# Embedding lookup, pairwise feature dot products and a three-layer top network

A Trainium2 kernel in raw Bass, and a series of changes to it. Each change is traced through the code, then its result is given.

The kernel looks up 26 embeddings for 512 samples. Eleven tables go through one-hot matmuls, with each table split into a high part rounded by ScalarE and a low remainder subtracted by VectorE; the other fifteen are gathered by Pool into `rows_sb`, a ring of three tile slots, and transposed on TensorE. All features meet in `xt`. For each of four 128-sample tiles TensorE forms the pairwise products in `ps_gram`, VectorE, joined by ScalarE on the last tile, packs the triangle into `z`, and three dense layers follow. Each engine runs its own instruction stream, and every hand-over between streams is a semaphore count, as is the order between dependent instructions within VectorE's or ScalarE's own stream.

## The inputs

The reference program's inputs, by name, type and shape:

~~~text
r_dense_features: float32 [512, 128]
ids: int32 [512, 26]
tbl_0: float32 [1250, 128]
tbl_1: float32 [1250, 128]
tbl_2: float32 [12500, 128]
tbl_3: float32 [1000, 128]
tbl_4: float32 [1000, 128]
tbl_5: float32 [1250, 128]
tbl_6: float32 [125000, 128]
tbl_7: float32 [1250, 128]
tbl_8: float32 [1000, 128]
tbl_9: float32 [1250, 128]
tbl_10: float32 [1000, 128]
tbl_11: float32 [1000, 128]
tbl_12: float32 [1250, 128]
tbl_13: float32 [12500, 128]
tbl_14: float32 [1000, 128]
tbl_15: float32 [1250, 128]
tbl_16: float32 [12500, 128]
tbl_17: float32 [1000, 128]
tbl_18: float32 [12500, 128]
tbl_19: float32 [1000, 128]
tbl_20: float32 [1000, 128]
tbl_21: float32 [12500, 128]
tbl_22: float32 [12500, 128]
tbl_23: float32 [12500, 128]
tbl_24: float32 [1000, 128]
tbl_25: float32 [1000, 128]
W_top1: float32 [607, 512]
b_top1: float32 [512]
W_top2: float32 [512, 256]
b_top2: float32 [256]
W_top3: float32 [256, 1]
~~~

## The kernel

This version passes the check below.

~~~python
from contextlib import ExitStack
import numpy as np
import concourse.bass as bass
from concourse import mybir
ALU = mybir.AluOpType
ACT = mybir.ActivationFunctionType
F32 = mybir.dt.float32
F32R = mybir.dt.float32r
BF16 = mybir.dt.bfloat16
I32 = mybir.dt.int32
I16 = mybir.dt.int16
P = 128
B = 512
D = 128
F = 26
N = F + 1
NPAD = 32
RUN = 4
TILES = B // P
BANK = 512
H1, H2 = 512, 256
M1, M2 = H1 // P, H2 // P
ONEHOT_TABLES = [4, 10, 11, 19, 20, 24, 25, 3, 8, 14, 0]
VP = 125
CHUNKS = [8] * 10 + [10]
CH = max(CHUNKS)
SIZES = sorted(set(CHUNKS))
FIRST_COLUMN = {c: sum(x + 1 for x in SIZES if x < c) for c in SIZES}
ROW_COLUMNS = sum(c + 1 for c in SIZES)
BEFORE_TABLE = [sum(c - 1 for c in CHUNKS[:h]) for h in range(len(CHUNKS))]
VP_A = VP // 16 * 16
NOH = len(ONEHOT_TABLES)
TABLE_RING = 4
WORK_RING = 2
ROWS_RING = 3
GATHERED = [f for f in range(F) if f not in ONEHOT_TABLES]
SOURCES = [f + 1 for f in GATHERED]
GROUPS = [(t, SOURCES[i:i + 4]) for t in range(TILES) for i in range(0, len(SOURCES), 4)]
GROUPS[-1:] = [(TILES - 1, GROUPS[-1][1][:-1]), (TILES - 1, GROUPS[-1][1][-1:])]
AFTER_LOOKUP = [[], [], [0], [], [1], [2], [], [3], [4], [], [5]]
IN_GRAM = [6, 7]
BEFORE_GRAM = [[], [10, 11]]
AT_END = [[8, 9], [12]]
LAST = [13, 14, 15, 16]
ORDER = sum(AFTER_LOOKUP, []) + IN_GRAM
for _t in range(TILES - 2):
    ORDER += BEFORE_GRAM[_t] + AT_END[_t]
ORDER += LAST
assert ORDER == list(range(len(GROUPS)))
GROUPS_UP_TO = [sum(t <= tile for t, _ in GROUPS) for tile in range(TILES)]
WARM_UP = 14
PACED_FROM = 7
HIGH, LOW = PARTS = range(2)
TRI = 3
TRIANGLE = []
_at = 0
for _i in range(0, N, TRI):
    TRIANGLE.append((_i, N - 1 - _i, _at))
    _at += TRI * (N - 1 - _i)
ZC = -(-_at // P)
ZUSED = _at
FIRST_COPIES = sum(at < P for _, _, at in TRIANGLE)
FIRST_ROWS = FIRST_COPIES * TRI
BY_VECTOR = len(TRIANGLE) - 2
def runs(features):
    out = []
    for slot, n in enumerate(features):
        if out and out[-1][1] + out[-1][2] == n:
            out[-1][2] += 1
        else:
            out.append([slot, n, 1])
    return out
def packed_w1(w1):
    first_row = [D + sum(N - 1 - a for a in range(i)) for i in range(N)]
    packed = np.zeros((ZC * P, H1), w1.dtype)
    for i, length, at in TRIANGLE:
        for u in range(TRI):
            left = N - 1 - (i + u)
            packed[at + u * length:at + u * length + left] = w1[first_row[i + u]:first_row[i + u] + left]
    chunks = list(packed.reshape(ZC, P, H1)) + [w1[0:D], w1[w1.shape[0] - D:]]
    return np.ascontiguousarray(np.stack(chunks, axis=1))
def build(nc, dense_by_column, ids, ids_by_table, tables, w1, w2, columns, identity, table_rows, out):
    with ExitStack() as ctx:
        def sb(name, shape, dt):
            return ctx.enter_context(nc.sbuf_tensor(name, shape, dt))
        def sem(name):
            return ctx.enter_context(nc.semaphore(name))
        ident_sb = sb("ident_sb", [P, P], F32)
        row_id = sb("row_id", [P, ROW_COLUMNS], F32)
        distance = sb("distance", [VP, B], F32)
        ident = ident_sb[:, :]
        zeros = sb("zeros", [P, BANK], BF16)
        ids_sb = sb("ids_sb", [P, TILES, F], I32)
        dense_sb = sb("dense_sb", [D, B], F32)
        rows_sb = sb("rows_sb", [P, ROWS_RING, len(GATHERED), D], F32)
        xt = sb("xt", [P, B // RUN, N, RUN], F32)
        table_sb = sb("table_sb", [VP, TABLE_RING, CH * D], F32)
        parts_sb = [sb(f"part{i}_sb", [VP, WORK_RING, CH * D], F32R) for i in PARTS]
        idrow = sb("idrow", [P, TABLE_RING, B], I16)
        onehot = sb("onehot", [VP, WORK_RING, CH, B], F32R)
        unread = sb("unread", [P, 256], F32)
        zz = sb("zz", [P, N + 1, NPAD], F32)
        z = sb("z", [P, ZC * P], F32)
        zt = sb("zt", [P, 2, ZC, P], F32)
        h1 = sb("h1", [P, 2, M1, P], F32)
        h2 = sb("h2", [P, TILES, M2, P], F32)
        w1_sb = sb("w1_sb", [P, ZC + 2, H1], F32)
        w1d = sb("w1d", [P, H1], F32)
        w2_sb = sb("w2_sb", [P, M1, H2], F32)
        columns_sb = sb("columns_sb", [P, M1 + 2 * M2], F32)
        b1_sb = columns_sb[:, 0:M1]
        b2_sb = columns_sb[:, M1:M1 + M2]
        w3_sb = columns_sb[:, M1 + M2:M1 + 2 * M2]
        y_sb = sb("y_sb", [P, P], F32)
        def bank(name, banks=1):
            return ctx.enter_context(nc.psum_tensor(name, [P, banks, BANK], F32))
        ps_a = bank("ps_a", 2)
        ps_rows = bank("ps_rows", 2)
        ps_gram = bank("ps_gram", 2)
        ps_z = bank("ps_z")
        ps_h2 = bank("ps_h2")
        SPB = NPAD // 2
        ids_landed = sem("ids_landed")
        ident_landed = sem("ident_landed")
        row_id_landed = sem("row_id_landed")
        dense_landed = sem("dense_landed")
        w1_landed = sem("w1_landed")
        layers_landed = sem("layers_landed")
        idrow_landed = [sem(f"idrow_landed{i}") for i in range(TABLE_RING)]
        table_landed = [sem(f"table_landed{i}") for i in range(TABLE_RING)]
        group_landed = [sem(f"group_landed{g}") for g in range(len(GROUPS))]
        unread_written = sem("unread_written")
        zeros_ready = sem("zeros_ready")
        gram_zeroed = sem("gram_zeroed")
        w1d_summed = sem("w1d_summed")
        onehot_ready = sem("onehot_ready")
        last_onehot_ready = sem("last_onehot_ready")
        dense_copied = sem("dense_copied")
        distance_ready = sem("distance_ready")
        part_ready = [sem(f"part{i}_ready") for i in PARTS]
        lookup_done = sem("lookup_done")
        lookup_copied = sem("lookup_copied")
        group_turned = sem("group_turned")
        group_copied = sem("group_copied")
        gram_done = sem("gram_done")
        blocks_turned = sem("blocks_turned")
        first_chunk_packed = sem("first_chunk_packed")
        triangle_packed = sem("triangle_packed")
        z_turned = sem("z_turned")
        z_copied = sem("z_copied")
        h1_done = sem("h1_done")
        h1_low_ready = sem("h1_low_ready")
        h1_high_ready = sem("h1_high_ready")
        h2_done = sem("h2_done")
        h2_ready = sem("h2_ready")
        y_done = sem("y_done")
        y_copied = sem("y_copied")
        stored = sem("stored")
        def diagonal(i, length):
            flat, step = zz[:, :, :].rearrange("p m n -> p (m n)"), NPAD + 1
            first = i * step + 1
            return flat[:, first:first + TRI * step].rearrange("p (r l) -> p r l", r=TRI)[:, :, 0:length]
        def z_bank(t, c):
            return ps_rows[:, 0, :] if t == TILES - 1 and c == 0 else ps_z[:, 0, :]
        def h2_block(t, m):
            return ps_rows[:, 1, 0:P] if t == TILES - 1 and m == M2 - 1 else ps_h2[:, 0, m * P:(m + 1) * P]
        def y_row(t):
            return ps_h2[NPAD * t:NPAD * t + 1, 0, H2:H2 + P]
        block = ctx.enter_context(nc.Block())
        @block.sync
        def _(sp):
            def load_table(h):
                s, f = h % TABLE_RING, ONEHOT_TABLES[h]
                if h >= TABLE_RING:
                    sp.wait_ge(lookup_done, h - TABLE_RING + 1)
                sp.dma_start(idrow[:, s, :], ids_by_table[h:h + 1, :].to_broadcast([P, B])).then_inc(idrow_landed[s], 16)
                n = CHUNKS[h] * D
                rows = tables[f].rearrange("(p c) d -> p (c d)", c=CHUNKS[h])
                sp.dma_start(table_sb[0:VP_A, s, 0:n], rows[0:VP_A, :]).then_inc(table_landed[s], 16)
                sp.dma_start(table_sb[VP_A:VP, s, 0:n], rows[VP_A:VP, :]).then_inc(table_landed[s], 16)
            sp.dma_start(ids_sb[:, :, :], ids).then_inc(ids_landed, 16)
            for h in range(NOH):
                load_table(h)
            sp.dma_start(w1_sb[:, :, :], w1).then_inc(w1_landed, 16)
            sp.dma_start(w2_sb[:, :, :], w2).then_inc(layers_landed, 16)
            sp.dma_start(columns_sb[:, :], columns).then_inc(layers_landed, 16)
            sp.wait_ge(y_copied, TILES)
            sp.dma_start(out.rearrange("(t p) o -> t (o p)", p=P), y_sb[0:P:NPAD, :]).then_inc(stored, 16)
            sp.wait_ge(stored, 16)
        @block.gpsimd
        def _(pool):
            paced = 0
            pool.wait_ge(ids_landed, 16)
            for g, (t, features) in enumerate(GROUPS):
                if t >= ROWS_RING and t != GROUPS[g - 1][0]:
                    pool.wait_ge(group_turned, GROUPS_UP_TO[t - ROWS_RING])
                for n in features:
                    f = n - 1
                    pool.indirect_dma_start(
                        rows_sb[:, t % ROWS_RING, GATHERED.index(f), :], None, tables[f],
                        bass.IndirectOffsetOnAxis(ids_sb[:, t, f:f + 1], 0),
                    ).then_inc(group_landed[g], 16)
                    if g >= PACED_FROM:
                        if paced:
                            pool.wait_ge(unread_written, paced)
                        paced += 1
                        pool.memset(unread[:, :], 0.0).then_inc(unread_written, 1)
        @block.tensor
        def _(pe):
            def lookup(h):
                w, chunks = h % WORK_RING, CHUNKS[h]
                if h >= 2:
                    pe.wait_ge(lookup_copied, h - 1)
                for part in PARTS:
                    pe.wait_ge(part_ready[part], h + 1)
                    for c in range(chunks):
                        if part == HIGH and c < chunks - 1:
                            pe.wait_ge(onehot_ready, BEFORE_TABLE[h] + c + 1)
                        elif part == HIGH:
                            pe.wait_ge(last_onehot_ready, h + 1)
                        last = pe.matmul(ps_a[:, h % 2, :], parts_sb[part][:, w, c * D:(c + 1) * D],
                                         onehot[:, w, c, :], start=(part == HIGH and c == 0),
                                         stop=(part == LOW and c == chunks - 1))
                last.then_inc(lookup_done, 1)
            def turn_group(g):
                t, features = GROUPS[g]
                if g >= 2:
                    pe.wait_ge(group_copied, g - 1)
                if g == 0:
                    pe.wait_ge(ident_landed, 16)
                pe.wait_ge(group_landed[g], 16 * len(features))
                for slot, n in enumerate(features):
                    last = pe.transpose(ps_rows[:, g % 2, slot * P:(slot + 1) * P],
                                        rows_sb[:, t % ROWS_RING, GATHERED.index(n - 1), :], ident)
                last.then_inc(group_turned, 1)
            def gram(t, half):
                if half == 0:
                    pe.wait_ge(group_copied, GROUPS_UP_TO[t])
                    pe.wait_ge(lookup_copied, NOH)
                    if t == 0:
                        pe.wait_ge(dense_copied, 1)
                        pe.wait_ge(gram_zeroed, 1)
                    else:
                        pe.wait_ge(blocks_turned, t)
                for s in range(SPB):
                    for j in range(P // NPAD):
                        b = t * P + j * NPAD + half * SPB + s
                        x = xt[:, b // RUN, :, b % RUN]
                        last = pe.matmul(ps_gram[j * NPAD:j * NPAD + N, half, s * N:(s + 1) * N], x, x,
                                         start=True, stop=True)
                if half == 1:
                    last.then_inc(gram_done, 1)
            def turn_z(t, chunks):
                if t < TILES - 1:
                    pe.wait_ge(triangle_packed, t + 1)
                elif 0 in chunks:
                    pe.wait_ge(first_chunk_packed, 1)
                else:
                    pe.wait_ge(triangle_packed, t + 2)
                if t:
                    pe.wait_ge(z_copied, t)
                for c in chunks:
                    last = pe.transpose(z_bank(t, c)[:, c * P:(c + 1) * P], z[:, c * P:(c + 1) * P], ident)
                last.then_inc(z_turned, 1)
            def layer1_dense(t):
                if t == 0:
                    pe.wait_ge(w1d_summed, 1)
                    pe.wait_ge(lookup_copied, NOH)
                else:
                    pe.wait_ge(h1_low_ready, t)
                    pe.wait_ge(h1_high_ready, t)
                for m in range(M1):
                    pe.matmul(ps_a[:, m // 2, (m % 2) * P:(m % 2 + 1) * P], w1d[:, m * P:(m + 1) * P],
                              dense_sb[:, t * P:(t + 1) * P], start=(m % 2 == 0), stop=False, skip_group_check=True)
            def layer1_pairs(t, k, chunks=range(ZC)):
                if k == 0:
                    if t == 0:
                        pe.wait_ge(w1_landed, 16)
                    pe.wait_ge(z_copied, t + 1 + (t == TILES - 1 and ZC - 1 in chunks))
                for m in range(2 * k, 2 * k + 2):
                    for c in chunks:
                        last = pe.matmul(ps_a[:, k, (m % 2) * P:(m % 2 + 1) * P], w1_sb[:, c, m * P:(m + 1) * P],
                                         zt[:, t % 2, c, :], start=False, stop=(c == ZC - 1), skip_group_check=True)
                if ZC - 1 in chunks:
                    last.then_inc(h1_done, 1)
            def layer2(t, half):
                if half == 0:
                    pe.wait_ge(layers_landed, 32)
                    if t:
                        pe.wait_ge(h2_ready, M2 * t)
                pe.wait_ge(h1_high_ready if half else h1_low_ready, t + 1)
                for k in range(half * M1 // 2, (half + 1) * M1 // 2):
                    for m in range(M2):
                        last = pe.matmul(ps_h2[:, 0, m * P:(m + 1) * P], w2_sb[:, k, m * P:(m + 1) * P], h1[:, t % 2, k, :],
                                         start=(k == 0 and m == 0), stop=(k == M1 - 1), skip_group_check=True)
                if half:
                    last.then_inc(h2_done, 1)
            def layer2_last():
                t = TILES - 1
                pe.wait_ge(y_copied, t)
                for half, ready in enumerate((h1_low_ready, h1_high_ready)):
                    pe.wait_ge(ready, t + 1)
                    for m in range(M2):
                        for k in range(half * M1 // 2, (half + 1) * M1 // 2):
                            last = pe.matmul(h2_block(t, m), w2_sb[:, k, m * P:(m + 1) * P], h1[:, t % 2, k, :],
                                             start=(k == 0), stop=(k == M1 - 1))
                        if half:
                            last.then_inc(h2_done, 1)
            def layer3(tiles):
                for k in range(M2):
                    if tiles[-1] == TILES - 1:
                        pe.wait_ge(h2_ready, M2 * (TILES - 1) + k + 1)
                    elif k == 0:
                        pe.wait_ge(h2_ready, M2 * (tiles[-1] + 1))
                    for t in tiles:
                        last = pe.matmul(y_row(t), w3_sb[:, k:k + 1], h2[:, t, k, :],
                                         start=(k == 0), stop=(k == M2 - 1))
                last.then_inc(y_done, 1)
            pe.wait_ge(zeros_ready, 1)
            for _ in range(WARM_UP):
                pe.matmul(ps_z[:, 0, :], zeros[:, 0:P], zeros[:, :], start=True, stop=True)
            for h in range(NOH):
                lookup(h)
                for g in AFTER_LOOKUP[h]:
                    turn_group(g)
            for half in range(2):
                gram(0, half)
                turn_group(IN_GRAM[half])
            layer1_dense(0)
            turn_z(0, range(ZC))
            for k in range(2):
                layer1_pairs(0, k)
            for t in range(TILES - 2):
                for g in BEFORE_GRAM[t]:
                    turn_group(g)
                for half in range(2):
                    gram(t + 1, half)
                    layer2(t, half)
                for g in AT_END[t]:
                    turn_group(g)
                layer1_dense(t + 1)
                turn_z(t + 1, range(ZC))
                for k in range(2):
                    layer1_pairs(t + 1, k)
            t = TILES - 2
            for g in LAST[:-1]:
                turn_group(g)
            layer2(t, 0)
            turn_group(LAST[-1])
            layer2(t, 1)
            t = TILES - 1
            for half in range(2):
                gram(t, half)
            layer1_dense(t)
            turn_z(t, range(1))
            layer3(range(TILES - 1))
            layer1_pairs(t, 0, range(1))
            turn_z(t, range(1, ZC))
            layer1_pairs(t, 1, range(1))
            layer1_pairs(t, 0, range(1, ZC))
            layer1_pairs(t, 1, range(1, ZC))
            layer2_last()
            layer3([t])
        @block.vector
        def _(dve):
            dve.memset(zeros[:, :], 0.0).then_inc(zeros_ready, 1)
            dve.memset(ps_gram[:, :, 0:SPB * N], 0.0).then_inc(gram_zeroed, 1)
            dve.wait_ge(row_id_landed, 16)
            def prepare_lookup(h):
                s, w = h % TABLE_RING, h % WORK_RING
                dve.wait_ge(idrow_landed[s], 16 * (h // TABLE_RING + 1))
                if h >= WORK_RING:
                    dve.wait_ge(lookup_done, h - WORK_RING + 1)
                first, n = FIRST_COLUMN[CHUNKS[h]], CHUNKS[h] * D
                for c in range(CHUNKS[h] - 1):
                    dve.tensor_scalar(onehot[:, w, c, :], idrow[0:VP, s, :],
                                      row_id[0:VP, first + c:first + c + 1], None, ALU.is_equal).then_inc(onehot_ready, 1)
                dve.wait_ge(part_ready[HIGH], h + 1)
                dve.tensor_tensor(parts_sb[LOW][:, w, 0:n], table_sb[:, s, 0:n], parts_sb[HIGH][:, w, 0:n].bitcast(F32),
                                  ALU.subtract).then_inc(part_ready[LOW], 1)
            for h in range(NOH):
                prepare_lookup(h)
            dve.memset(z[:, ZUSED:], 0.0)
            dve.wait_ge(w1_landed, 16)
            dve.tensor_tensor(w1d[:, :], w1_sb[:, ZC, :], w1_sb[:, ZC + 1, :], ALU.add).then_inc(w1d_summed, 1)
            for t in range(TILES):
                dve.wait_ge(gram_done, t + 1)
                if t:
                    dve.wait_ge(triangle_packed, t)
                blocks = ps_gram[:, :, 0:SPB * N].rearrange("p k (s m) -> p m k s", m=N)
                if t < TILES - 1:
                    dve.transpose(zz[:, 0:N, :], blocks).then_inc(blocks_turned, 1)
                    dve.wait_ge(blocks_turned, t + 1)
                else:
                    dve.transpose(zz[:, 0:FIRST_ROWS, :], blocks[:, 0:FIRST_ROWS]).then_inc(blocks_turned, 1)
                    dve.transpose(zz[:, FIRST_ROWS:N, :], blocks[:, FIRST_ROWS:N]).then_inc(blocks_turned, 1)
                    dve.wait_ge(blocks_turned, t + 2)
                if t:
                    dve.wait_ge(z_turned, t)
                for i, length, at in TRIANGLE if t < TILES - 1 else TRIANGLE[FIRST_COPIES:BY_VECTOR]:
                    last = dve.tensor_copy(
                        z[:, at:at + TRI * length].rearrange("p (r l) -> p r l", r=TRI),
                        diagonal(i, length))
                last.then_inc(triangle_packed, 1)
                dve.wait_ge(h1_done, 2 * (t + 1))
                if t == 0:
                    dve.wait_ge(layers_landed, 32)
                if t >= 2:
                    dve.wait_ge(h2_done, t - 1)
                for m in range(M1 // 2, M1):
                    last = dve.tensor_scalar(h1[:, t % 2, m, :], ps_a[:, 1, (m % 2) * P:(m % 2 + 1) * P],
                                             b1_sb[:, m:m + 1], 0.0, ALU.add, ALU.max)
                last.then_inc(h1_high_ready, 1)
        @block.scalar
        def _(act):
            def round_table(h):
                s, w = h % TABLE_RING, h % WORK_RING
                act.wait_ge(table_landed[s], 32 * (h // TABLE_RING + 1))
                if h >= WORK_RING:
                    act.wait_ge(lookup_done, h - WORK_RING + 1)
                n = CHUNKS[h] * D
                act.copy(parts_sb[HIGH][:, w, 0:n], table_sb[:, s, 0:n]).then_inc(part_ready[HIGH], 1)
            def last_onehot(h):
                s, w = h % TABLE_RING, h % WORK_RING
                negated = FIRST_COLUMN[CHUNKS[h]] + CHUNKS[h]
                act.wait_ge(idrow_landed[s], 16 * (h // TABLE_RING + 1))
                if h:
                    act.wait_ge(last_onehot_ready, h)
                act.activation(distance[:, :], idrow[0:VP, s, :], ACT.Abs, bias=row_id[0:VP, negated:negated + 1]) \
                   .then_inc(distance_ready, 1)
                if h >= WORK_RING:
                    act.wait_ge(lookup_done, h - WORK_RING + 1)
                act.wait_ge(distance_ready, h + 1)
                act.activation(onehot[:, w, CHUNKS[h] - 1, :], distance[:, :], ACT.Relu, bias=1.0, scale=-1.0) \
                   .then_inc(last_onehot_ready, 1)
            def copy_lookup(h):
                act.wait_ge(lookup_done, h + 1)
                act.copy(xt[:, :, ONEHOT_TABLES[h] + 1, :],
                         ps_a[:, h % 2, :].rearrange("p (q r) -> p q r", r=RUN)).then_inc(lookup_copied, 1)
            def copy_group(g):
                t, features = GROUPS[g]
                act.wait_ge(group_turned, g + 1)
                for slot, n, count in runs(features):
                    last = act.copy(
                        xt[:, t * P // RUN:(t + 1) * P // RUN, n:n + count, :].rearrange("p q n r -> p n q r"),
                        ps_rows[:, g % 2, slot * P:(slot + count) * P].rearrange("p (n q r) -> p n q r", n=count, r=RUN))
                last.then_inc(group_copied, 1)
            def pack_triangle(copies, turned, packed):
                act.wait_ge(blocks_turned, turned)
                act.wait_ge(z_turned, TILES - 1)
                for i, length, at in copies:
                    last = act.copy(z[:, at:at + TRI * length].rearrange("p (r l) -> p r l", r=TRI),
                                    diagonal(i, length))
                last.then_inc(packed, 1)
            def copy_z(t, chunks=range(ZC)):
                first, count = chunks[0], len(chunks)
                act.wait_ge(z_turned, t + 1 + (first > 0))
                if t >= 2:
                    act.wait_ge(h1_done, 2 * (t - 1))
                act.copy(zt[:, t % 2, first:first + count, :],
                         z_bank(t, first)[:, first * P:(first + count) * P].rearrange("p (c b) -> p c b", c=count)) \
                   .then_inc(z_copied, 1)
            def relu1_low(t):
                act.wait_ge(h1_done, 2 * t + 1)
                if t == 0:
                    act.wait_ge(layers_landed, 32)
                if t >= 2:
                    act.wait_ge(h2_done, t - 1)
                for m in range(M1 // 2):
                    last = act.activation(h1[:, t % 2, m, :], ps_a[:, 0, m * P:(m + 1) * P], ACT.Relu, bias=b1_sb[:, m:m + 1])
                last.then_inc(h1_low_ready, 1)
            def relu2(t):
                for m in range(M2):
                    act.wait_ge(h2_done, t + 1 + (m if t == TILES - 1 else 0))
                    act.activation(h2[:, t, m, :], h2_block(t, m), ACT.Relu, bias=b2_sb[:, m:m + 1]) \
                       .then_inc(h2_ready, 1)
            def copy_y(t):
                act.wait_ge(y_done, 2 if t == TILES - 1 else 1)
                act.copy(y_sb[NPAD * t:NPAD * t + 1, :], y_row(t)).then_inc(y_copied, 1)
            act.dma_start(row_id[:, :], table_rows).then_inc(row_id_landed, 16)
            act.dma_start(dense_sb[:, :], dense_by_column).then_inc(dense_landed, 16)
            act.dma_start(ident_sb[:, :], identity).then_inc(ident_landed, 16)
            act.wait_ge(row_id_landed, 16)
            for h in range(WORK_RING):
                last_onehot(h)
                round_table(h)
            act.wait_ge(dense_landed, 16)
            act.copy(xt[:, :, 0, :], dense_sb[:, :].rearrange("p (q r) -> p q r", r=RUN)).then_inc(dense_copied, 1)
            for h in range(NOH):
                copy_lookup(h)
                if h + WORK_RING < NOH:
                    round_table(h + WORK_RING)
                    last_onehot(h + WORK_RING)
                for g in AFTER_LOOKUP[h]:
                    copy_group(g)
            for g in IN_GRAM:
                copy_group(g)
            copy_z(0)
            for t in range(TILES - 2):
                relu1_low(t)
                for g in BEFORE_GRAM[t]:
                    copy_group(g)
                relu2(t)
                for g in AT_END[t]:
                    copy_group(g)
                copy_z(t + 1)
            t = TILES - 2
            relu1_low(t)
            for g in LAST:
                copy_group(g)
            relu2(t)
            pack_triangle(TRIANGLE[:FIRST_COPIES], TILES, first_chunk_packed)
            copy_z(t + 1, range(1))
            pack_triangle(TRIANGLE[BY_VECTOR:], TILES + 1, triangle_packed)
            copy_z(t + 1, range(1, ZC))
            for t in range(TILES - 1):
                copy_y(t)
            t = TILES - 1
            relu1_low(t)
            relu2(t)
            copy_y(t)
_INPUTS = [f"tbl_{f}" for f in range(F)]
def kernel(**inputs):
    import concourse.bacc as bacc
    from concourse.bass_utils import run_bass_kernel_spmd
    nc = bacc.Bacc("TRN2", target_bir_lowering=False, num_devices=1)
    arrays = {name: np.ascontiguousarray(inputs[name]) for name in _INPUTS}
    arrays["dense_by_column"] = np.ascontiguousarray(np.asarray(inputs["r_dense_features"]).T)
    ids = np.asarray(inputs["ids"])
    arrays["ids_by_table"] = np.ascontiguousarray(ids.T[ONEHOT_TABLES].astype(np.int16))
    arrays["ids"] = np.ascontiguousarray(ids.reshape(TILES, P, F).transpose(1, 0, 2))
    arrays["w1"] = packed_w1(np.asarray(inputs["W_top1"]))
    arrays["w2"] = np.ascontiguousarray(np.asarray(inputs["W_top2"]).reshape(M1, P, H2).transpose(1, 0, 2))
    b1, b2, w3 = (np.asarray(inputs[name]) for name in ("b_top1", "b_top2", "W_top3"))
    arrays["columns"] = np.ascontiguousarray(
        np.concatenate([b1.reshape(M1, P).T, b2.reshape(M2, P).T, w3.reshape(M2, P).T], axis=1))
    arrays["identity"] = np.eye(P, dtype=np.float32)
    columns = []
    for c in SIZES:
        rows = np.arange(P * c, dtype=np.float32).reshape(P, c)
        columns += [rows, -rows[:, c - 1:]]
    arrays["table_rows"] = np.ascontiguousarray(np.concatenate(columns, axis=1))
    a = {name: nc.dram_tensor(name, x.shape, mybir.dt.from_np(x.dtype), kind="ExternalInput").ap()
         for name, x in arrays.items()}
    out = nc.dram_tensor("y", (B, 1), F32, kind="ExternalOutput").ap()
    build(nc, a["dense_by_column"], a["ids"], a["ids_by_table"], [a[f"tbl_{f}"] for f in range(F)],
          a["w1"], a["w2"], a["columns"], a["identity"], a["table_rows"], out)
    result = run_bass_kernel_spmd(nc, [arrays], core_ids=[0])
    return result.results[0]["y"]
~~~

## The check

Each version is built for the chip and then run in the instruction-level simulator with its race detector on. The run must end, and the outputs must be finite and agree with the reference within bounds. A version can fail by a data race (a PSUM bank conflict among them), a semaphore race, a deadlock, NaN or inf, wrong values, a read of memory that it has not written, or a refusal by the build. The simulator fills memory that was never written with NaN and refuses most reads of bytes that still belong to an earlier tile.

## Change 1, to the kernel above

~~~diff
--- before.py
+++ after.py
@@ -200,11 +200,6 @@
                         rows_sb[:, t % ROWS_RING, GATHERED.index(f), :], None, tables[f],
                         bass.IndirectOffsetOnAxis(ids_sb[:, t, f:f + 1], 0),
                     ).then_inc(group_landed[g], 16)
-                    if g >= PACED_FROM:
-                        if paced:
-                            pool.wait_ge(unread_written, paced)
-                        paced += 1
-                        pool.memset(unread[:, :], 0.0).then_inc(unread_written, 1)
         @block.tensor
         def _(pe):
             def lookup(h):
~~~

The change removes the `pool.memset` of `unread` and the `unread_written` wait that followed each gather from group `PACED_FROM` on, so the gathers are issued without pacing. Two things are to be checked: whether the `group_turned` wait alone keeps each gather from overwriting a `rows_sb` slot still to be read, and whether no remaining instruction waits on `unread_written` or reads `unread`.

`ROWS_RING` is 3 and `TILES` is 4, so only tile 3 returns to a used slot, slot 0. Fifteen gathered tables give 4 groups per tile, and splitting the last group makes 17, so `GROUPS_UP_TO` is [4, 8, 12, 17]. At g = 12 Pool waits `group_turned` for 4 before it issues any gather of groups 12 to 16. PE increments it once per group, in ascending order, on the group's last transpose. The Trainium skill ("TensorE: Matmul & The Clock Gate") states that matmuls complete in program order, so a count of 4 means tile 0's rows have been read. In the other direction, `pe.wait_ge(group_landed[g], 16 * len(features))` asks a semaphore of that group alone for its full sum. Both directions are ordered without pacing.

The deleted block held both `pool.wait_ge(unread_written, paced)` and the `pool.memset` that wrote `unread` and incremented the semaphore. What stays is four definitions, `PACED_FROM = 7`, `paced = 0`, the buffer `unread` and the semaphore `unread_written`, and no instruction uses any of them. The wait left together with its increments, so Pool cannot block on it, and the unfilled `unread` feeds no operand.

Verdict: it passes the check.

Result: the version passed the check.

## Change 2, on top of change 1

~~~diff
--- before.py
+++ after.py
@@ -49,7 +49,8 @@
 assert ORDER == list(range(len(GROUPS)))
 GROUPS_UP_TO = [sum(t <= tile for t, _ in GROUPS) for tile in range(TILES)]
 WARM_UP = 14
-PACED_FROM = 7
+KEPT_BUSY = [16, 10, 10]
+BUSY_COLUMNS = B
 HIGH, LOW = PARTS = range(2)
 TRI = 3
 TRIANGLE = []
@@ -98,7 +99,7 @@
         parts_sb = [sb(f"part{i}_sb", [VP, WORK_RING, CH * D], F32R) for i in PARTS]
         idrow = sb("idrow", [P, TABLE_RING, B], I16)
         onehot = sb("onehot", [VP, WORK_RING, CH, B], F32R)
-        unread = sb("unread", [P, 256], F32)
+        unread = sb("unread", [VP, B], F32)
         zz = sb("zz", [P, N + 1, NPAD], F32)
         z = sb("z", [P, ZC * P], F32)
         zt = sb("zt", [P, 2, ZC, P], F32)
@@ -129,7 +130,6 @@
         idrow_landed = [sem(f"idrow_landed{i}") for i in range(TABLE_RING)]
         table_landed = [sem(f"table_landed{i}") for i in range(TABLE_RING)]
         group_landed = [sem(f"group_landed{g}") for g in range(len(GROUPS))]
-        unread_written = sem("unread_written")
         zeros_ready = sem("zeros_ready")
         gram_zeroed = sem("gram_zeroed")
         w1d_summed = sem("w1d_summed")
@@ -189,7 +189,6 @@
             sp.wait_ge(stored, 16)
         @block.gpsimd
         def _(pool):
-            paced = 0
             pool.wait_ge(ids_landed, 16)
             for g, (t, features) in enumerate(GROUPS):
                 if t >= ROWS_RING and t != GROUPS[g - 1][0]:
@@ -378,7 +377,13 @@
             dve.memset(z[:, ZUSED:], 0.0)
             dve.wait_ge(w1_landed, 16)
             dve.tensor_tensor(w1d[:, :], w1_sb[:, ZC, :], w1_sb[:, ZC + 1, :], ALU.add).then_inc(w1d_summed, 1)
+            def keep_busy(count):
+                for _ in range(count):
+                    dve.tensor_scalar(unread[:, 0:BUSY_COLUMNS], idrow[0:VP, (NOH - 1) % TABLE_RING, 0:BUSY_COLUMNS],
+                                      row_id[0:VP, 0:1], None, ALU.is_equal)
             for t in range(TILES):
+                if t < len(KEPT_BUSY):
+                    keep_busy(KEPT_BUSY[t])
                 dve.wait_ge(gram_done, t + 1)
                 if t:
                     dve.wait_ge(triangle_packed, t)
@@ -397,6 +402,8 @@
                         z[:, at:at + TRI * length].rearrange("p (r l) -> p r l", r=TRI),
                         diagonal(i, length))
                 last.then_inc(triangle_packed, 1)
+                if t < len(KEPT_BUSY):
+                    keep_busy(KEPT_BUSY[t] // 2)
                 dve.wait_ge(h1_done, 2 * (t + 1))
                 if t == 0:
                     dve.wait_ge(layers_landed, 32)
~~~

The change drops the `unread_written` semaphore, resizes `unread`, and adds `keep_busy`, which issues repeated `dve.tensor_scalar` comparisons into `unread` around each of the first three tiles' gram unpacking. Two things are to be checked: whether successive writes of `unread` are ordered as the race detector requires, and whether the `idrow` slot and `row_id` column that `keep_busy` reads have landed and are not rewritten meanwhile.

`keep_busy` issues `count` copies of one `dve.tensor_scalar`, each writing `unread[:, 0:BUSY_COLUMNS]`, which is all 512 columns on 125 partitions. The loop body holds neither a `wait_ge` nor a `then_inc`. The first call, `keep_busy(16)` at t = 0, puts sixteen such writes back to back. No earlier DVE wait reaches further into DVE's own work than `lookup_done` at 9 in `prepare_lookup(10)`, which covers it only as far as the low part of table 8. The Trainium skill ("VectorE: DVE Perf Modes") says that the drain between VectorE instructions is a start-to-start gap and no data-visibility fence. The second write of `unread` is therefore unordered after the first.

The reads are sound. Slot (11 - 1) % 4 = 2 of `idrow` is loaded for h = 2, 6 and 10, and `prepare_lookup(10)` waited for all 48 counts; `row_id` is loaded once and awaited at the start.

The break is write after write at the second comparison. Both instructions store identical values into a buffer used only as an output, so a chip's result would be unharmed, but the race rule of the check is violated.

Verdict: it fails with a data race.

Result: the version failed with a data race.

~~~text
RaceCondition: Single-core race (core 0)
WRITE(unread) without proper synchronization with prior op WRITE(unread) which is DVE instruction #95, but this WRITE is only synchronized with DVE instructions through #74.
Prior Instruction I-1504 : DVE TensorScalarPtr out=[dt.float32@unread_set:[[512, 125], [1, 512]]] in=[dt.int16@idrow_set+1024:[[2048, 125], [1, 512]], dt.float32@row_id_set:[[20, 125], [1, 1]]] op0=AluOpType.is_equal reverse0=False op1=AluOpType.bypass reverse1=False apply_transpose=False is_tensor_scalar_addr=False is_scalar_tensor_tensor=False is_tensor_tensor_scan=False negate_second_output=False 
[cut]
~~~

## Change 3, on top of change 1

This one passes the check and is taken as given; later changes start from it.

~~~diff
--- before.py
+++ after.py
@@ -49,7 +49,6 @@
 assert ORDER == list(range(len(GROUPS)))
 GROUPS_UP_TO = [sum(t <= tile for t, _ in GROUPS) for tile in range(TILES)]
 WARM_UP = 14
-PACED_FROM = 7
 HIGH, LOW = PARTS = range(2)
 TRI = 3
 TRIANGLE = []
@@ -98,7 +97,6 @@
         parts_sb = [sb(f"part{i}_sb", [VP, WORK_RING, CH * D], F32R) for i in PARTS]
         idrow = sb("idrow", [P, TABLE_RING, B], I16)
         onehot = sb("onehot", [VP, WORK_RING, CH, B], F32R)
-        unread = sb("unread", [P, 256], F32)
         zz = sb("zz", [P, N + 1, NPAD], F32)
         z = sb("z", [P, ZC * P], F32)
         zt = sb("zt", [P, 2, ZC, P], F32)
@@ -129,7 +127,6 @@
         idrow_landed = [sem(f"idrow_landed{i}") for i in range(TABLE_RING)]
         table_landed = [sem(f"table_landed{i}") for i in range(TABLE_RING)]
         group_landed = [sem(f"group_landed{g}") for g in range(len(GROUPS))]
-        unread_written = sem("unread_written")
         zeros_ready = sem("zeros_ready")
         gram_zeroed = sem("gram_zeroed")
         w1d_summed = sem("w1d_summed")
@@ -189,7 +186,6 @@
             sp.wait_ge(stored, 16)
         @block.gpsimd
         def _(pool):
-            paced = 0
             pool.wait_ge(ids_landed, 16)
             for g, (t, features) in enumerate(GROUPS):
                 if t >= ROWS_RING and t != GROUPS[g - 1][0]:
~~~

## Change 4, on top of change 3

~~~diff
--- before.py
+++ after.py
@@ -49,6 +49,8 @@
 assert ORDER == list(range(len(GROUPS)))
 GROUPS_UP_TO = [sum(t <= tile for t, _ in GROUPS) for tile in range(TILES)]
 WARM_UP = 14
+KEPT_BUSY = [16, 10, 10]
+BUSY_COLUMNS = B
 HIGH, LOW = PARTS = range(2)
 TRI = 3
 TRIANGLE = []
@@ -97,6 +99,7 @@
         parts_sb = [sb(f"part{i}_sb", [VP, WORK_RING, CH * D], F32R) for i in PARTS]
         idrow = sb("idrow", [P, TABLE_RING, B], I16)
         onehot = sb("onehot", [VP, WORK_RING, CH, B], F32R)
+        unread = sb("unread", [VP, B], F32)
         zz = sb("zz", [P, N + 1, NPAD], F32)
         z = sb("z", [P, ZC * P], F32)
         zt = sb("zt", [P, 2, ZC, P], F32)
@@ -127,6 +130,7 @@
         idrow_landed = [sem(f"idrow_landed{i}") for i in range(TABLE_RING)]
         table_landed = [sem(f"table_landed{i}") for i in range(TABLE_RING)]
         group_landed = [sem(f"group_landed{g}") for g in range(len(GROUPS))]
+        unread_written = sem("unread_written")
         zeros_ready = sem("zeros_ready")
         gram_zeroed = sem("gram_zeroed")
         w1d_summed = sem("w1d_summed")
@@ -362,13 +366,18 @@
                 dve.wait_ge(idrow_landed[s], 16 * (h // TABLE_RING + 1))
                 if h >= WORK_RING:
                     dve.wait_ge(lookup_done, h - WORK_RING + 1)
-                first, n = FIRST_COLUMN[CHUNKS[h]], CHUNKS[h] * D
+                first = FIRST_COLUMN[CHUNKS[h]]
+                half = CHUNKS[h] // 2
                 for c in range(CHUNKS[h] - 1):
+                    if c == half:
+                        dve.wait_ge(part_ready[HIGH], h + 1)
+                        make_low(s, w, slice(0, half * D))
                     dve.tensor_scalar(onehot[:, w, c, :], idrow[0:VP, s, :],
                                       row_id[0:VP, first + c:first + c + 1], None, ALU.is_equal).then_inc(onehot_ready, 1)
-                dve.wait_ge(part_ready[HIGH], h + 1)
-                dve.tensor_tensor(parts_sb[LOW][:, w, 0:n], table_sb[:, s, 0:n], parts_sb[HIGH][:, w, 0:n].bitcast(F32),
-                                  ALU.subtract).then_inc(part_ready[LOW], 1)
+                make_low(s, w, slice(half * D, CHUNKS[h] * D))
+            def make_low(s, w, columns):
+                dve.tensor_tensor(parts_sb[LOW][:, w, columns], table_sb[:, s, columns],
+                                  parts_sb[HIGH][:, w, columns].bitcast(F32), ALU.subtract).then_inc(part_ready[LOW], 1)
             for h in range(NOH):
                 prepare_lookup(h)
             dve.memset(z[:, ZUSED:], 0.0)
~~~

The change splits each table's subtraction into `parts_sb[LOW]` into two `make_low` calls, the first placed midway through the one-hot comparisons, and declares `unread`, `unread_written` and two constants. Two things are to be checked: whether the two slices cover all columns, each after `part_ready[HIGH]`, and whether the `part_ready[LOW]` count awaited in `lookup` implies that both halves of that table are written.

For eight chunks `half` is 4, so the slices are 0 to 512 and 512 to 1024; for ten chunks they are 0 to 640 and 640 to 1280. The first `make_low` follows `dve.wait_ge(part_ready[HIGH], h + 1)` in the same stream, and the second comes after the remaining comparisons. The columns are covered and the high part is ready for both. The new constants, buffer and semaphore emit no instruction.

Each `make_low` increments `part_ready[LOW]`, so a table now adds 2, while `lookup` still executes `pe.wait_ge(part_ready[part], h + 1)`. For table 0 the wait asks for 1, which the first half alone supplies. In its high pass PE has waited `onehot_ready` up to 7, which covers the comparison c = 6, the instruction just before the second `make_low`. The low pass then reads c = 0 to 3 from the finished half, and at c = 4 reads columns 512 to 640 of `parts_sb[LOW]` with no order after their writer.

Table 1's wait for 2 is met by table 0's two increments. PE runs table 0 first, so the race is met there, and a chip could multiply by bytes not yet written.

Verdict: it fails with a data race.

Result: the version failed with a data race.

~~~text
RaceCondition: Single-core race (core 0)
READ(part1_sb) without proper synchronization with prior op WRITE(part1_sb) which is DVE instruction #11, but this READ is only synchronized with DVE instructions through #10.
Prior Instruction I-1390 : DVE TensorTensor out=[dt.float32r@part1_sb_set+512:[[2560, 125], [1, 512]]] in=[dt.float32@table_sb_set+512:[[5120, 125], [1, 512]], dt.float32@part0_sb_set+512:[[2560, 125], [1, 512]]] op=AluOpType.subtract  update:S[part1_ready]++1
Current Instruction I-322 :  PE Matmult out=[dt.float32@ps_a_set:[[1024, 128], [1, 512]]] in=[dt.float32r@onehot_set+2048:[[10240, 125], [1, 512]], dt.float32r@part1_sb_set+512:[[2560, 125], [1, 128]]] start_tensor_calc=False stop_tensor_calc=False tile_size=(128, 128) tile_position=(0, 0) 
~~~
